# A change to a kernel

A Trainium2 kernel in raw Bass. Each change is traced through the code before it is run; then its result is given, and at the end why.

## The inputs

The reference program's inputs, by name, type and shape:

~~~text
x: float32 [6250, 256]
src: int32 [206250]
dst: int32 [206250]
L0_gnn_W_l: float32 [256, 256]
L0_gnn_b_l: float32 [256]
L0_gnn_W_r: float32 [256, 256]
L0_gnn_ln_gamma: float32 [256]
L0_gnn_ln_beta: float32 [256]
L0_ffn_gate_w: float32 [256, 16]
L0_ffn_gate_b: float32 [16]
L0_ffn_w1: float32 [16, 256, 512]
L0_ffn_b1: float32 [16, 512]
L0_ffn_w2: float32 [16, 512, 256]
L0_ffn_b2: float32 [16, 256]
L0_ffn_gamma: float32 [256]
L0_ffn_beta: float32 [256]
~~~

## The kernel

This version passes the check below. Parts that the changes do not touch are left out, as marked.

~~~python
from contextlib import ExitStack
import concourse.bass as bass
from concourse import mybir
F32 = mybir.dt.float32
I32 = mybir.dt.int32
ALU = mybir.AluOpType
ACT = mybir.ActivationFunctionType
AX = mybir.AxisListType
P = 128
EPS = 1e-5
class Tile:
    def __init__(self, i, c, unroll):
        self.i, self.c, self.unroll = i, c, unroll
        self.slot = c % 2
        self.n = unroll * i + c if isinstance(i, int) else i * unroll + c
    def __add__(self, k):
        return Tile(self.i, self.c + k, self.unroll)
    def inside(self, total):
        return not isinstance(self.i, int) or 0 <= self.n < total
    def slot_of(self, slots):
        return self.c % slots
    def uses(self, slots):
        assert self.unroll % slots == 0
        return self.i * (self.unroll // slots) + self.c // slots + 1
def pipelined(eng, total, before, after, step, unroll=2):
# ... lines 26 to 34 left out
def build(nc, x, src_t, dst_t, edges, heads, w_l, w_r, b_l, gamma1, beta1, gate_w, gate_b, w1, b1, w2, b2,
          gamma2, beta2, out):
    NODES, D = out.shape
    T = x.shape[0] // P
    CHUNKS = edges.shape[0]
    E, _, F = w1.shape
    KD, KF = D // P, F // P
    CPT = src_t.shape[1] // T
    MARGIN = 6
    RING, OHS = 11, 15
# ... lines 45 to 49 left out
    NI = -(-(CHUNKS + T - 1) // P) * P
# ... lines 51 to 53 left out
    assert T == B * NB and T % 2 == 1
    JPB = 3
    G0 = T // 2 + 1
    GROUPS = ((0, G0), (G0, T))
    JOBS = [-(-(2 * (b - a) * P + E * (P - 1)) // P) for a, b in GROUPS]
    JOB0 = (0, JOBS[0])
    MT = sum(JOBS)
    WITH_JOBS = T - JOBS[0] // JPB
    assert JOBS[0] == JPB * (T - WITH_JOBS) and WITH_JOBS % 2 == 1 and WITH_JOBS > G0 and JOBS[0] % 6 == 0
    LS, US = 3, 6
    LOOPED = G0 // US
    assert all(j > 6 + 12 * LOOPED for j in JOBS)
# ... lines 66 to 71 stand in the diff
    with ExitStack() as ctx:
        def sb(name, cols, dt=F32):
            return ctx.enter_context(nc.sbuf_tensor(name, [P, cols], dt))
        def sem(name):
# ... lines 76 to 120 stand in the diff
        starts = part(0, CHUNKS)
        head_i = pairs_f[:, 0:CHUNKS].bitcast(I32)
        chunk_no = pairs_f[:, CHUNKS:2 * CHUNKS]
        junk = pairs_f[:, 0:CHUNKS]
        cursor[0] = 0
        rows_g = part(0, 16 * RS)
        onehot_g = part(0, 16 * P)
        wl_sb = sb("wl_sb", KD * D)
        wr_sb = sb("wr_sb", KD * D)
        bl_sb = sb("bl_sb", D)
        g1_sb = sb("g1_sb", D)
        be1_sb = sb("be1_sb", D)
        gw_sb = sb("gw_sb", KD * E)
# ... lines 134 to 139 stand in the diff
        rel_now = sb("rel_now", 2 * CPT)
        flag_f, flag_i = sb("flag_f", 1), sb("flag_i", 1, I32)
        iota3 = sb("iota3", 3 * P)
        d_stat, d_mv, d_var, d_std, d_rstd = [sb(f"d_{n}", US * w) for n, w in
                                              (("stat", 6), ("mv", 2), ("var", 1), ("std", 1), ("rstd", 1))]
# ... lines 145 to 149 left out
        be2_sb = sb("be2_sb", D)
# ... lines 151 to 170 left out
        et_i = sb("et_i", MT, I32)
        turns = sem("turns")
        stage = [sem(f"stage{i}_done") for i in range(7)]
        heads_in, params_in, late_in = sem("heads_in"), sem("params_in"), sem("late_in")
        x_in = [sem(f"x_in{i}") for i in range(NB)]
        chunkno_ready, consts_ready, masks_ready, acc_zero = sem("chunkno_ready"), sem("consts_ready"), sem("masks_ready"), sem("acc_zero")
        chunk_ready, nt_ready = sem("chunk_ready"), sem("nt_ready")
        pairs_in, pairs_ready, tables_t = sem("pairs_in"), sem("pairs_ready"), sem("tables_t")
        tc_ready, ti_ready, ti_out, ti_in = sem("tc_ready"), sem("ti_ready"), sem("ti_out"), sem("ti_in")
        var_ready, std_ready, norm_ready = sem("var_ready"), sem("std_ready"), sem("norm_ready")
        xn_even, xn_odd, xn_out = sem("xn_even"), sem("xn_odd"), sem("xn_out")
        idx_ready, oh_ready, mm_done, acc_done = sem("idx_ready"), sem("oh_ready"), sem("mm_done"), sem("acc_done")
        rows_in = [sem(f"rows_in{k}") for k in range(16)]
        xs0_out = sem("xs0_out")
        tables_in, ok_ready, ok_summed = sem("tables_in"), sem("ok_ready"), sem("ok_summed")
        now_ready, ohe_ready, mme_done = sem("now_ready"), sem("ohe_ready"), sem("mme_done")
        rowse_in = [sem(f"rowse_in{k}") for k in range(RING)]
# ... lines 188 to 193 stand in the diff
        routed, sc_out = sem("routed"), sem("sc_out")
        job_in = [sem(f"job_in{k}") for k in range(LS)]
        y_out = [sem(f"y_out{k}") for k in range(2)]
        xt_done, xst_ready, h_done, ht_ready, y_done, y_ready = [sem(n) for n in (
            "xt_done", "xst_ready", "h_done", "ht_ready", "y_done", "y_ready")]
        dy_in = [sem(f"dy_in{k}") for k in range(US)]
        dy_used, dvar_ready, dstd_ready, do_ready, d_out = [sem(n) for n in ("dy_used", "dvar_ready", "dstd_ready", "do_ready", "d_out")]
        EVEN = (B + 1) // 2
        block = ctx.enter_context(nc.Block())
        def is_even(eng):
            return eng.If(eng.value_load(flag_i[0:1, 0:1], min_val=0, max_val=P) >= P)
        def turn(eng, s, value):
            if isinstance(value, int):
                if value > 0:
                    eng.wait_ge(s, value)
            else:
                eng.wait_ge(s, value)
                eng.sem_inc(turns, 1)
        def stage_end(eng, k):
            eng.drain().then_inc(stage[k], 1)
            eng.wait_ge(stage[k], 5)
        def cols(t, n, width):
            return t[:, bass.ds(n * width, width)] if not isinstance(n, int) else t[:, n * width:(n + 1) * width]
        def rows3(t, n):
            r = t[bass.ds(n * (B * P), B * P), :] if not isinstance(n, int) else t[n * B * P:(n + 1) * B * P, :]
            return r.rearrange("(t p) d -> p t d", p=P)
        def by_tile(a):
# ... lines 221 to 226 stand in the diff
                step(Tile(0, c, 12), c == start, False)
            with eng.Fori(0, LOOPED) as i:
                for c in range(12):
                    step(Tile(i, start + 6 + c, 12), False, False)
                    if others:
                        others(i, c)
            for c in range(start + 6 + 12 * LOOPED, end):
                step(Tile(0, c, 12), False, c == end - 1)
        @block.sync
        def _(sp):
            sp.dma_start(dst_i, dst_t).then_inc(heads_in, 16)
            for c in range(NB):
                sp.dma_start(by_tile(cols(xn, c, B * D)), rows3(x, c)).then_inc(x_in[c], 16)
            sp.dma_start(src_all, src_t).then_inc(tables_in, 16)
            for dst, src in ((g2_sb, gamma2), (be2_sb, beta2), (g1_sb, gamma1), (be1_sb, beta1)):
                sp.dma_start(dst[:, :], src.to_broadcast([P, D])).then_inc(params_in, 16)
            sp.dma_start(bl_sb[0:1, :], b_l).then_inc(params_in, 16)
            sp.dma_start(gb_sb[0:1, :], gate_b).then_inc(params_in, 16)
            for dst, src in ((wl_sb, w_l), (wr_sb, w_r), (gw_sb, gate_w)):
                sp.dma_start(dst[:, :].rearrange("p (k n) -> p k n", k=KD), src.rearrange("(k p) n -> p k n", p=P)).then_inc(params_in, 16)
            for c in range(NB):
                sp.wait_ge(xn_even, EVEN * (c + 1))
                sp.wait_ge(xn_odd, (B - EVEN) * (c + 1))
                sp.dma_start(rows3(xn_d, c), by_tile(cols(xn, c, B * D))).then_inc(xn_out, 16)
            sp.wait_ge(xn_out, 16 * NB)
# ... lines 252 to 257 stand in the diff
            def node_load(n):
                turn(sp, nt_done, n)
                turn(sp, s_ready, n)
                sp.dma_start(nxn[:, :], dram_rows(xn_d, n)).then_inc(node_in, 16)
# ... lines 262 to 282 stand in the diff
                sp.wait_ge(sc_out, 32 * b)
                for c in range(LS):
                    job_load(g, Tile(0, JOB0[g] + c, 12))
# ... lines 286 to 304 stand in the diff
                sp.dma_start(tt_d, item_ti[0:IC, :]).then_inc(ti_out, 16)
                sp.wait_ge(ti_out, 16)
                sp.dma_start(tile_of_item[0:1, :], tt_d.rearrange("(a j) p -> a (j p)", a=1)).then_inc(ti_in, 16)
                sp.wait_ge(ti_in, 16)
                stage_end(sp, 1)
# ... lines 310 to 335 stand in the diff
            stage_end(sp, 6)
        @block.gpsimd
        def _(pool):
            def count_up(t, pattern, base=0, channel_multiplier=0):
                return pool.iota(t, pattern=pattern, base=base, channel_multiplier=channel_multiplier, allow_small_or_imprecise_dtypes=True)
            count_up(first_node, [[P, T], [0, CPT]]).then_inc(consts_ready, 1)
            count_up(item_no[:, :], [[P, IC]], channel_multiplier=1).then_inc(consts_ready, 1)
            count_up(iota3[:, :], [[1, 3 * P]], base=-P).then_inc(consts_ready, 1)
            count_up(e_no[:, :], [[1, E]]).then_inc(consts_ready, 1)
            count_up(m_no[:, :], [[1, max(JOBS)]]).then_inc(consts_ready, 1)
# ... lines 346 to 355 left out
            def gather_tile(t):
                turn(pool, now_ready, 2 * t.n + 2)
                for j in range(CPT):
# ... lines 359 to 361 left out
                    pool.indirect_dma_start(rows[:, k * RS:k * RS + D], None, xn_d,
                                            bass.IndirectOffsetOnAxis(ap=src_now[:, at:at + 1], axis=0)).then_inc(rowse_in[k], 16)
            def scatter(g):
                pool.wait_ge(routed, g + 1)
# ... lines 366 to 380 left out
            with pool.Else():
                count_up(chunk_no, [[1, CHUNKS]]).then_inc(chunkno_ready, 1)
                pool.memset(acc[:, :], 0.0).then_inc(acc_zero, 1)
                pool.wait_ge(chunk_ready, 1)
                for j in range(IC):
                    pool.indirect_dma_start(pairs_i[:, j * 2 * P:(j + 1) * 2 * P], None, edges,
                                            bass.IndirectOffsetOnAxis(ap=item_ci[:, j:j + 1], axis=0)).then_inc(pairs_in, 16)
                pool.wait_ge(pairs_in, 16 * IC)
                stage_end(pool, 1)
                with pool.Fori(0, NI // 16) as g:
                    for q in range(4):
                        turn(pool, idx_ready, 4 * g + q + 1)
                        for k in range(4 * q, 4 * q + 4):
                            pool.indirect_dma_start(rows_g[:, k * RS:k * RS + D], None, xn_d,
                                                    bass.IndirectOffsetOnAxis(ap=src_stage[:, k:k + 1], axis=0)).then_inc(rows_in[k], 16)
# ... lines 396 to 400 left out
            for n in range(T):
# ... lines 402 to 404 left out
                if n >= US:
                    pool.wait_ge(dy_used, n - US + 1)
                for c, slot in enumerate((d_y1, d_y2)):
                    at = 2 * n + c
                    pool.indirect_dma_start(slot[:, k * D:(k + 1) * D], None, ys_d[n >= G0],
                                            bass.IndirectOffsetOnAxis(ap=pos_i[:, at:at + 1], axis=0)).then_inc(dy_in[k], 16)
            stage_end(pool, 6)
        @block.scalar
        def _(act):
# ... lines 414 to 416 left out
            with act.Fori(0, NB) as i:
                for k in range(EVEN, B):
                    n = B * i + k
                    act.activation(cols(xn, n, D), cols(xn, n, D), ACT.Identity,
                                   scale=cols(st["rstd"], n, 1), bias=cols(st["nmr"], n, 1)).then_inc(xn_odd, 1)
            stage_end(act, 0)
            def node_act(piece, n):
                if piece == "t":
                    turn(act, nt_done, n + 1)
                    act.activation(aggx_t[:, :], bank[2][:, :], ACT.Copy).then_inc(ntt_ready, 1)
                elif piece == "gelu":
                    turn(act, f_done, n + 1)
                    act.activation(f_s[:, :], bank[3][:, 0:D], ACT.Gelu).then_inc(gelu_done, 1)
# ... lines 430 to 432 left out
                elif piece == "std2":
                    turn(act, var2_ready, n + 1)
                    act.activation(nstd[:, :], nvar[:, :], ACT.Sqrt).then_inc(std2_ready, 1)
                elif piece == "keep":
# ... lines 437 to 451 stand in the diff
                act.wait_ge(diff_ready, g + 1)
                act.activation(ed[:, a:b], v2[:, a:b], ACT.Exp).then_inc(exp_ready, 1)
            NODE_PIECES = ("t", "gelu", "std1", "std2", "keep")
            WITH_JOB_PIECES = (("x", 0), ("relu", 0), ("x", 1), "t", ("relu", 1), "gelu", "std1", ("x", 2), "std2", ("relu", 2), "keep")
            def stage_tile(t):
                turn(act, mme_done, (t.n - 1) * PER_TILE)
                act.activation(src_now[:, t.slot * CPT:(t.slot + 1) * CPT], cols(src_all, t.n, CPT), ACT.Copy).then_inc(now_ready, 1)
                act.activation(rel_now[:, t.slot * CPT:(t.slot + 1) * CPT], cols(rel_all, t.n, CPT), ACT.Copy).then_inc(now_ready, 1)
            with is_even(act):
                stage_tile(Tile(0, 0, 2))
                stage_tile(Tile(0, 1, 2))
                with act.Fori(0, (WITH_JOBS - 1) // 2) as i:
                    for c in (1, 2):
                        t = Tile(i, c, 2)
                        stage_tile(t + 1)
# ... lines 467 to 472 stand in the diff
                    for piece in WITH_JOB_PIECES:
                        if isinstance(piece, str):
                            node_act(piece, t.n - 1)
                        else:
                            job_act(piece[0], jobs[piece[1]])
                with act.Fori(0, (T - WITH_JOBS) // 2 - 1) as i:
                    for c in range(2):
                        tile_step(Tile(i, WITH_JOBS + c, 2), [Tile(i, JPB * c + k, 2 * JPB) for k in range(JPB)], True)
                for c in range(2):
                    tile_step(Tile(0, T - 2 + c, 2), [Tile(0, JOBS[0] - (2 - c) * JPB + k, 2 * JPB) for k in range(JPB)], c == 0)
                for piece in NODE_PIECES:
                    node_act(piece, T - 1)
            with act.Else():
# ... lines 486 to 489 left out
                for j in range(IC):
                    act.activation(pairs_f[:, j * 2 * P + P:(j + 1) * 2 * P], pairs_i[:, j * 2 * P + P:(j + 1) * 2 * P],
                                   ACT.Identity, bias=item_nt[:, j:j + 1]).then_inc(pairs_ready, 1)
                act.wait_ge(tables_t, 2 * IC + 1)
                act.activation(item_ti[0:IC, :], bank[3][0:IC, 2 * P:3 * P], ACT.Copy).then_inc(ti_ready, 1)
                for b in range(0, IC, 4):
                    n = min(4, IC - b) * P
                    act.activation(item_src[:, b * P:b * P + n], bank[b // 4][:, 0:n], ACT.Copy)
                    act.activation(item_dst[:, b * P:b * P + n], bank[4 + b // 4][:, 0:n], ACT.Copy)
                stage_end(act, 1)
                with act.Fori(0, NI // 16) as g:
                    for q in range(4):
                        turn(act, mm_done, 16 * g + 4 * q + 4)
                        act.activation(src_stage[:, 4 * q:4 * q + 4], item_src[:, bass.ds(16 * g + 4 * q, 4)], ACT.Copy).then_inc(idx_ready, 1)
                stage_end(act, 2)
                with act.Fori(0, T) as n:
                    for piece in NODE_PIECES:
# ... lines 507 to 515 stand in the diff
                    act.activation(d_std[:, :], d_var[:, :], ACT.Sqrt).then_inc(dstd_ready, 1)
            dense_jobs(1, act, lambda job, first, last: [job_act("x", job), job_act("relu", job)], d_std_of)
            stage_end(act, 5)
            with act.Fori(LOOPED, T // US + 1) as block:
                d_std_of(block, 7)
            stage_end(act, 6)
        @block.tensor
        def _(pe):
            pe.wait_ge(masks_ready, 2)
            pe.wait_ge(ok_ready, 1)
            pe.matmul(bank[0][0:1, 0:1], ones[:, 0:1], flag_f[:, :], start=True, stop=True).then_inc(ok_summed, 1)
            pe.sem_inc(xst_ready, 1)
            pe.sem_inc(ht_ready, 1)
            stage_end(pe, 0)
            def node_pe(piece, n):
                if piece == "transpose":
# ... lines 532 to 535 left out
                    for k in range(KD):
                        ins = pe.transpose(bank[2][:, D + k * P:D + (k + 1) * P], nxn[:, k * P:(k + 1) * P], ident[:, :])
                    ins.then_inc(nt_done, 1)
                elif piece == "linear":
                    turn(pe, ntt_ready, n + 1)
                    f = bank[3][:, 0:D]
                    for k in range(KD):
                        pe.matmul(f, aggx_t[:, k * P:(k + 1) * P], wl_sb[:, k * D:(k + 1) * D], start=k == 0, stop=False)
                    for k in range(KD):
                        pe.matmul(f, aggx_t[:, D + k * P:D + (k + 1) * P], wr_sb[:, k * D:(k + 1) * D], start=False, stop=False)
                    pe.matmul(f, ones[0:1, :], bl_sb[0:1, :], start=False, stop=True).then_inc(f_done, 1)
                elif piece == "transpose2":
                    turn(pe, xn2_ready, n + 1)
                    for k in range(KD):
                        ins = pe.transpose(bank[4][:, k * P:(k + 1) * P], xn2_s[:, k * P:(k + 1) * P], ident[:, :])
                    ins.then_inc(xn2t_done, 1)
                elif piece == "gate":
                    turn(pe, xn2t_ready, n + 1)
                    g = bank[3][:, D:D + E]
# ... lines 555 to 564 stand in the diff
                    ins.then_inc(xt_done, 1)
                elif piece == "h":
                    turn(pe, xst_ready, job.n + 2)
                    turn(pe, ht_ready, job.n + 1)
                    for f in range(KF):
                        for d in range(KD):
                            ins = pe.matmul(bank[6][:, f * P:(f + 1) * P], w1_s[k][:, d * F + f * P:d * F + (f + 1) * P],
# ... lines 572 to 582 stand in the diff
                    job_pe("xt", job)
                job_pe("h", job)
                if not last:
                    job_pe("xt", job + 1)
                if not first:
                    job_pe("y", job + -1)
                if last:
                    job_pe("y", job)
            def route_pe(g):
                a, b = GROUPS[g]
                pe.wait_ge(both_ready, g + 1)
                for m, mask in enumerate((below, ones)):
                    pe.matmul(bank[5 + m][:, 0:(b - a) * E], mask[:, :], both[:, 0:(b - a) * E], start=True, stop=True).then_inc(counts_done, 1)
            JOB_AT = {0: ("xt", 0), 2: ("h", 0), 5: ("y", 0), 9: ("xt", 1), 12: ("h", 1), 16: ("y", 1), 19: ("xt", 2), 22: ("h", 2), 26: ("y", 2)}
            PE_AT = {10: "transpose", 13: "linear", 24: "transpose2", 28: "gate"}
            def sum_tile(t, first=False, jobs=None):
                for j in range(CPT):
# ... lines 600 to 604 left out
                    k = j % RING
                    turn(pe, rowse_in[k], (t.n * (CPT // RING) + j // RING + 1) * 16)
                    for m, side in enumerate(parts[j]):
                        at = (ends[j] - len(parts[j]) + m) % OHS
                        starts_here = (side == 1 and j == CPT - MARGIN) or (first and j == 0)
                        ends_here = side == -1 and j == MARGIN - 1
                        pe.matmul(bank[(t.slot + side) % 2][:, 0:DA], onehot[:, at * P:(at + 1) * P], rows[:, k * RS:k * RS + DA],
                                  start=starts_here, stop=ends_here).then_inc(mme_done, 1)
            with is_even(pe):
                sum_tile(Tile(0, 0, 2), first=True)
                with pe.Fori(0, (WITH_JOBS - 1) // 2) as i:
                    sum_tile(Tile(i, 1, 2))
# ... lines 617 to 622 stand in the diff
                for b in range(2):
                    pe.matmul(bank[b][:, 0:DA], zeros[:, 0:P], iota3[:, 0:DA], start=False, stop=True).then_inc(mme_done, 1)
                for piece in PE_AT.values():
                    node_pe(piece, T - 1)
            with pe.Else():
                pe.wait_ge(pairs_ready, 1 + IC)
                for j in range(IC):
                    pe.transpose(bank[j // 4][:, j % 4 * P:(j % 4 + 1) * P], pairs_f[:, j * 2 * P:j * 2 * P + P], ident[:, :]).then_inc(tables_t, 1)
                    pe.transpose(bank[4 + j // 4][:, j % 4 * P:(j % 4 + 1) * P], pairs_f[:, j * 2 * P + P:(j + 1) * 2 * P], ident[:, :]).then_inc(tables_t, 1)
                pe.wait_ge(tc_ready, 1)
                assert 12 < IC <= 14
                pe.transpose(bank[3][0:IC, 2 * P:3 * P], item_tc[:, :], ident[:, :]).then_inc(tables_t, 1)
                stage_end(pe, 1)
                pe.sem_inc(mm_done, 16)
                with pe.Fori(0, NI // 16) as g:
                    for k in range(16):
# ... lines 639 to 642 left out
                        pe.matmul(bank[k % 8][:, 0:DA], onehot_g[:, k * P:(k + 1) * P], rows_g[:, k * RS:k * RS + DA],
                                  start=True, stop=True).then_inc(mm_done, 1)
                stage_end(pe, 2)
                with pe.Fori(0, T) as n:
                    for piece in PE_AT.values():
                        node_pe(piece, n)
# ... lines 649 to 654 stand in the diff
            pe.wait_ge(routed, 2)
            dense_jobs(1, pe, dense_pe)
            stage_end(pe, 5)
            stage_end(pe, 6)
        @block.vector
        def _(dve):
            def then(_):
                dve.drain()
            def var_of(stat, mv, var):
                then(dve.bn_aggr(mv, stat))
                return dve.tensor_scalar(var, mv[:, 1:2], EPS, None, ALU.add)
# ... lines 666 to 687 left out
            then(dve.scalar_tensor_tensor(out=st["var"][:, :], in0=st["dif"][:, :], scalar=D / 4, in1=st["var"][:, :],
                                          op0=ALU.mult, op1=ALU.add))
            dve.tensor_scalar(st["var"][:, :], st["var"][:, :], 1.0 / D, EPS, ALU.mult, ALU.add).then_inc(var_ready, 1)
            dve.tensor_scalar(st["mean"][:, :], st["sum"][:, :], 0.5, None, ALU.mult)
            dve.wait_ge(std_ready, 1)
            then(dve.reciprocal(st["rstd"][:, :], st["std"][:, :]))
            then(dve.scalar_tensor_tensor(out=st["nmr"][:, :], in0=st["mean"][:, :], scalar=-1.0, in1=st["rstd"][:, :],
                                          op0=ALU.mult, op1=ALU.mult).then_inc(norm_ready, 1))
            with dve.Fori(0, NB) as i:
                for k in range(EVEN):
                    n = B * i + k
                    dve.tensor_scalar(cols(xn, n, D), cols(xn, n, D), cols(st["mean"], n, 1), cols(st["rstd"], n, 1),
                                      ALU.subtract, ALU.mult).then_inc(xn_even, 1)
            dve.sem_inc(y_ready, 1)
# ... lines 702 to 707 stand in the diff
            stage_end(dve, 0)
            def node_dve(piece, n, total=None):
                if piece == "s":
                    turn(dve, node_in, 32 * n + 32)
                    then(dve.tensor_tensor(s_s[:, :], nx[:, :], nxn[:, :], ALU.add).then_inc(s_ready, 1))
                    dve.tensor_tensor(s_s[:, :], s_s[:, :], be1_sb[:, :], ALU.add)
                elif piece == "mean":
                    then(dve.tensor_scalar(deg_s[:, :], total[:, D:DA], 1.0, None, ALU.max))
                    then(dve.reciprocal(deg_s[:, :], deg_s[:, :]))
                    dve.tensor_scalar(agg_s[:, :], total[:, 0:D], deg_s[:, :], None, ALU.mult).then_inc(agg_ready, 1)
# ... lines 718 to 721 left out
                elif piece == "x1":
                    turn(dve, std1_ready, n + 1)
                    then(dve.reciprocal(nrstd[:, :], nstd[:, :]))
                    then(dve.tensor_scalar(f_s[:, :], f_s[:, :], nmv[:, 0:1], nrstd[:, :], ALU.subtract, ALU.mult))
                    then(dve.tensor_tensor(f_s[:, :], f_s[:, :], g1_sb[:, :], ALU.mult))
                    then(dve.tensor_tensor(x1_s[:, :], f_s[:, :], s_s[:, :], ALU.add))
                    then(dve.bn_stats(nstat[:, :], x1_s[:, :]))
                    then(var_of(nstat[:, :], nmv[:, :], nvar[:, :]).then_inc(var2_ready, 1))
                elif piece == "xn2":
                    turn(dve, std2_ready, n + 1)
# ... lines 732 to 738 stand in the diff
                elif piece == "logits":
                    turn(dve, lg_done, n + 1)
                    dve.tensor_copy(cols(logits, n, E), bank[3][:, D:D + E]).then_inc(lg_ready, 1)
# ... lines 742 to 751 stand in the diff
                def te(x):
                    return x[:, 0:N].rearrange("p (t e) -> p t e", e=E)
                def over_e(x):
                    return x.rearrange("p (t a) -> p t a", a=1).to_broadcast([P, b - a, E])
                def over_t(x):
                    return x.rearrange("p (a e) -> p a e", a=1).to_broadcast([P, b - a, E])
                for lg, v, i, oh in ((logits[:, a * E:b * E], v1, i1, oh1), (lg2, v2, i2, oh2)):
                    v, i = v[:, a:b], i[:, a:b]
                    then(dve.tensor_reduce(out=v, in_=te(lg), axis=AX.X, op=ALU.max))
                    then(dve.tensor_tensor(te(eq), te(lg), over_e(v), ALU.is_equal))
                    then(dve.scalar_tensor_tensor(out=te(cand), in0=te(eq), scalar=-float(E), in1=over_t(e_no[:, :]), op0=ALU.mult, op1=ALU.add))
                    then(dve.tensor_reduce(out=i, in_=te(cand), axis=AX.X, op=ALU.min))
                    then(dve.tensor_tensor(te(oh), te(cand), over_e(i), ALU.is_equal))
                    if oh is oh1:
                        then(dve.scalar_tensor_tensor(out=lg2[:, 0:N], in0=oh[:, 0:N], scalar=-3.0e38, in1=lg, op0=ALU.mult, op1=ALU.add))
                dve.tensor_tensor(both[:, 0:N], oh1[:, 0:N], oh2[:, 0:N], ALU.add).then_inc(both_ready, 1)
# ... lines 768 to 798 left out
                dve.sem_inc(routed, 1)
            JOB_AT = {10: 0, 19: 1, 29: 2}
            def onehots_of(t, first=False, jobs=None):
                turn(dve, now_ready, 2 * t.n + 2)
                for j in range(CPT):
# ... lines 804 to 810 left out
                    for m, side in enumerate(parts[j]):
                        at = (ends[j] - len(parts[j]) + m) % OHS
                        dve.tensor_scalar(onehot[:, at * P:(at + 1) * P], iota3[:, (side + 1) * P:(side + 2) * P],
                                          rel_now[:, t.slot * CPT + j:t.slot * CPT + j + 1], None, ALU.is_equal).then_inc(ohe_ready, 1)
# ... lines 815 to 827 left out
            with dve.Else():
# ... lines 829 to 837 left out
                dve.tensor_scalar(item_nt[:, :], item_t[:, :], -float(P), None, ALU.mult).then_inc(nt_ready, 1)
# ... lines 839 to 843 left out
                dve.sem_inc(acc_done, 8)
# ... lines 845 to 850 left out
                def accumulate(q, item0):
                    _, tiles = nc.values_load_multi_w_load_instructions(
                        tile_of_item[0:1, bass.ds(item0, 4)], engines=(mybir.EngineType.DVE,), min_val=0, max_val=T - 1)
                    turn(dve, mm_done, item0 + 20)
                    for k in range(4):
                        a = acc[:, bass.ds(tiles[k] * DA, DA)]
                        dve.tensor_tensor(a, a, bank[4 * (q % 2) + k][:, 0:DA], ALU.add).then_inc(acc_done, 1)
# ... lines 858 to 873 left out
            def combine(block, k):
# ... lines 875 to 880 left out
                then(dve.scalar_tensor_tensor(out=o, in0=d_y2[:, k * D:(k + 1) * D], scalar=cols(p2, n, 1), in1=o, op0=ALU.mult, op1=ALU.add).then_inc(dy_used, 1))
                dve.bn_stats(d_stat[:, 6 * k:6 * k + 6], o)
            def variances(tiles):
# ... lines 884 to 887 left out
                dve.tensor_scalar(d_var[:, 0:tiles], d_mv[:, 0:2 * tiles].rearrange("p (b c) -> p b c", c=2)[:, :, 1], EPS, None, ALU.add).then_inc(dvar_ready, 1)
            def deviations(block):
                turn(dve, dstd_ready, block + 1)
                then(dve.reciprocal(d_rstd[:, :], d_std[:, :]))
            def results(block, ks, last):
                for k in ks:
# ... lines 894 to 904 stand in the diff
                elif c == US:
                    variances(US)
                elif c == 8:
                    deviations(block)
                    results(block, (0, 1), False)
                elif c == 9:
                    results(block, (2, 3), False)
                elif c == 10:
                    results(block, (4, 5), True)
            dense_jobs(1, dve, lambda job, first, last: job_dve(job), beside_jobs)
            stage_end(dve, 5)
            with dve.Fori(LOOPED, T // US) as block:
# ... lines 917 to 927 left out
def kernel(**inputs):
# ... lines 929 to 937 left out
    experts, _, f = a["L0_ffn_w1"].shape
# ... lines 939 to 943 left out
    edges = edges.reshape(2, -1, 128)
    src_t, dst_t = edges[0].T, edges[1].T
    edges = edges[:, :chunks].transpose(1, 0, 2)
    arrays = {
        "x": x, "src_t": src_t, "dst_t": dst_t,
        "edges": edges.reshape(chunks, 256),
        "heads": edges[:, 1, 0].reshape(1, chunks),
# ... lines 951 to 957 stand in the diff
    nc = bacc.Bacc("TRN2", target_bir_lowering=False, num_devices=1)
    arrays = {f"in_{name}": np.ascontiguousarray(v) for name, v in arrays.items()}
    args = [nc.dram_tensor(name, v.shape, mybir.dt.from_np(v.dtype), kind="ExternalInput").ap() for name, v in arrays.items()]
    out = nc.dram_tensor("out", (nodes, d), F32, kind="ExternalOutput").ap()
# ... lines 962 to 964 left out
~~~

## The check

Each version is built for the chip and then run in the instruction-level simulator with its race detector on. The run must end, and the outputs must be finite and agree with the reference within bounds. A version can fail by a data race, a semaphore race, a deadlock, NaN or inf, wrong values, a read of memory that it has not written, or a refusal by the build. The simulator fills memory that was never written with NaN and refuses most reads of bytes that still belong to an earlier tile.

## Change 1, to the kernel above

~~~diff
--- before.py
+++ after.py
@@ -66,6 +66,7 @@
     DA = D + 1
     RS = D + 4
     xn_d = nc.dram_tensor("xn_d", [T * P, D], F32).ap()
+    x1_d = nc.dram_tensor("x1_d", [T * P, D], F32).ap()
     xs_d = [nc.dram_tensor(f"xs{g}_d", [JOBS[g] * P, D], F32).ap() for g in range(2)]
     ys_d = [nc.dram_tensor(f"ys{g}_d", [JOBS[g] * P, D], F32).ap() for g in range(2)]
     tt_d = nc.dram_tensor("tt_d", [IC, P], I32).ap()
@@ -76,45 +77,45 @@
             return ctx.enter_context(nc.semaphore(name))
         bank = [ctx.enter_context(nc.psum_tensor(f"bank{i}", [P, 512], F32)) for i in range(8)]
         XN = T * D
-        WORK = T * DA + 3 * NI + 8
-        big = sb("big", 2 * XN + WORK)
+        WORK = 30810
+        big = sb("big", XN + WORK)
         xn2_all = big[:, 0:XN]
-        x1b_all = big[:, XN:2 * XN]
         cursor = [0]
         def part(base, cols):
             at = base + cursor[0]
             cursor[0] += cols
-            assert base + cursor[0] <= 2 * XN + WORK
+            assert base + cursor[0] <= (XN + WORK if base else XN)
             return big[:, at:at + cols]
         xn = xn2_all
+        cursor[0] = 0
+        rows = part(XN, RING * RS)
+        onehot = part(XN, OHS * P)
+        src_all = part(XN, T * CPT).bitcast(I32)
+        rel_all = part(XN, T * CPT)
+        w2_base = cursor[0]
         dst_i = part(XN, T * CPT).bitcast(I32)
         first_node = part(XN, T * CPT)
         inside_ = part(XN, T * CPT)
-        cursor[0] = 0
-        rows = part(2 * XN, RING * RS)
-        onehot = part(2 * XN, OHS * P)
-        src_all = part(2 * XN, T * CPT).bitcast(I32)
-        rel_all = part(2 * XN, T * CPT)
+        cursor[0] = w2_base
+        w2_sb = part(XN, E * KF * D)
         job_base = cursor[0]
-        w1_s = [part(2 * XN, KD * F) for _ in range(LS)]
-        w2_s = [part(2 * XN, KF * D) for _ in range(LS)]
-        b1_s = [part(2 * XN, KF) for _ in range(LS)]
-        b2_s = [part(2 * XN, D) for _ in range(LS)]
-        xs_s = [part(2 * XN, D) for _ in range(LS)]
-        xs_t = part(2 * XN, D)
-        h_t = [part(2 * XN, F) for _ in range(2)]
-        y_s = [part(2 * XN, D) for _ in range(2)]
+        w1_s = [part(XN, KD * F) for _ in range(LS)]
+        b2_s = [part(XN, D) for _ in range(LS)]
+        xs_s = [part(XN, D) for _ in range(LS)]
+        xs_t = part(XN, D)
+        h_t = [part(XN, F) for _ in range(2)]
+        y_s = [part(XN, D) for _ in range(2)]
         TE = G0 * E
         cursor[0] = job_base
-        eq, cand, oh1, oh2, lg2, both, cum, tot, inc, pos_all, prod = [part(2 * XN, TE) for _ in range(11)]
-        cmp_ = part(2 * XN, max(JOBS) * E)
+        eq, cand, oh1, oh2, lg2, both, cum, tot, inc, pos_all, prod = [part(XN, TE) for _ in range(11)]
+        cmp_ = part(XN, max(JOBS) * E)
         cursor[0] = 0
-        d_y1, d_y2, d_o = [part(2 * XN, US * D) for _ in range(3)]
+        d_y1, d_y2, d_o, d_x1 = [part(XN, US * D) for _ in range(4)]
         cursor[0] = 0
-        acc = part(2 * XN, T * DA)
-        tile_of_item = part(2 * XN, NI).bitcast(I32)
-        item_src = part(2 * XN, NI).bitcast(I32)
-        item_dst = part(2 * XN, NI + 8)
+        acc = part(XN, T * DA)
+        tile_of_item = part(XN, NI).bitcast(I32)
+        item_src = part(XN, NI).bitcast(I32)
+        item_dst = part(XN, NI + 8)
         cursor[0] = 0
         pairs_i = part(0, IC * 2 * P).bitcast(I32)
         pairs_f = part(0, IC * 2 * P)
@@ -134,6 +135,8 @@
         gb_sb = sb("gb_sb", E)
         logits = sb("logits", T * E)
         nx, nxn, agg_s, f_s, s_s, x1_s, xn2_s, xn2_t = [sb(f"node_{n}", D) for n in ("x", "xn", "agg", "f", "s", "x1", "xn2", "xn2_t")]
+        x1b_s = sb("node_x1b", D)
+        b1_sb = sb("b1_sb", E * KF)
         aggx_t = sb("node_aggx_t", 2 * D)
         deg_s, nstat, nmv, nvar, nstd, nrstd = sb("deg_s", 1), sb("nstat", 6), sb("nmv", 2), sb("nvar", 1), sb("nstd", 1), sb("nrstd", 1)
         src_now = sb("src_now", 2 * CPT, I32)
@@ -188,6 +191,7 @@
         node_in, s_ready, agg_ready, nt_done, ntt_ready = sem("node_in"), sem("s_ready"), sem("agg_ready"), sem("nt_done"), sem("ntt_ready")
         f_done, gelu_done, var1_ready, std1_ready, var2_ready, std2_ready = [sem(n) for n in (
             "f_done", "gelu_done", "var1_ready", "std1_ready", "var2_ready", "std2_ready")]
+        x1b_ready, x1b_out, w2_in, d_x1_in, d_x1_used = [sem(n) for n in ("x1b_ready", "x1b_out", "w2_in", "d_x1_in", "d_x1_used")]
         xn2_ready, xn2_kept, xn2t_done, xn2t_ready, lg_done, lg_ready = [sem(n) for n in (
             "xn2_ready", "xn2_kept", "xn2t_done", "xn2t_ready", "lg_done", "lg_ready")]
         diff_ready, exp_ready, both_ready, counts_done = sem("diff_ready"), sem("exp_ready"), sem("both_ready"), sem("counts_done")
@@ -221,6 +225,9 @@
             return a.rearrange("p (t d) -> p t d", d=D)
         def dram_rows(t, n, count=P):
             return t[bass.ds(n * P, count), :] if not isinstance(n, int) else t[n * P:n * P + count, :]
+        def expert_of(eng, job):
+            return eng.value_load(et_i[0:1, bass.ds(job.n, 1)] if not isinstance(job.n, int) else et_i[0:1, job.n:job.n + 1],
+                                  min_val=0, max_val=E - 1)
         def dense_jobs(g, eng, step, others=None):
             start, end = JOB0[g], JOB0[g] + JOBS[g]
             for c in range(start, start + 6):
@@ -252,6 +259,11 @@
             sp.wait_ge(tables_in, 16)
             sp.wait_ge(params_in, 16 * 9)
             stage_end(sp, 0)
+            sp.dma_start(b1_sb[:, :], b1).then_inc(w2_in, 16)
+            def w2_load():
+                for e in range(E):
+                    sp.dma_start(w2_sb.rearrange("p (e k h) -> p e k h", e=E, k=KF)[:, e],
+                                 w2.rearrange("e (k p) h -> p e k h", p=P)[:, e]).then_inc(w2_in, 16)
             for g in range(2):
                 sp.dma_start(xs_d[g].rearrange("(p m) d -> p m d", p=P),
                              zeros[:, :].rearrange("p (a d) -> p a d", a=1).to_broadcast([P, JOBS[g], D])).then_inc(xs0_out, 16)
@@ -262,21 +274,19 @@
                 sp.dma_start(nx[:, :], dram_rows(x, n)).then_inc(node_in, 16)
             def job_load(g, job):
                 k = job.slot_of(LS)
-                e = sp.value_load(et_i[0:1, bass.ds(job.n, 1)] if not isinstance(job.n, int) else et_i[0:1, job.n:job.n + 1],
-                                  min_val=0, max_val=E - 1)
+                e = expert_of(sp, job)
                 sp.dma_start(xs_s[k], dram_rows(xs_d[g], (job + -JOB0[g]).n)).then_inc(job_in[k], 16)
+                sp.dma_start(b2_s[k], b2[bass.ds(e, 1), :].to_broadcast([P, D])).then_inc(job_in[k], 16)
                 sp.dma_start(w1_s[k].rearrange("p (a k f) -> p a k f", a=1, k=KD),
                              w1[bass.ds(e, 1)].rearrange("e (k p) f -> p e k f", p=P)).then_inc(job_in[k], 16)
-                sp.dma_start(b1_s[k].rearrange("p (a k) -> p a k", a=1),
-                             b1[bass.ds(e, 1)].rearrange("e p k -> p e k")).then_inc(job_in[k], 16)
-                sp.dma_start(w2_s[k].rearrange("p (a k h) -> p a k h", a=1, k=KF),
-                             w2[bass.ds(e, 1)].rearrange("e (k p) h -> p e k h", p=P)).then_inc(job_in[k], 16)
-                sp.dma_start(b2_s[k], b2[bass.ds(e, 1), :].to_broadcast([P, D])).then_inc(job_in[k], 16)
             def job_step(g, job, load=True):
                 turn(sp, y_ready, job.n + 2)
                 if load:
                     job_load(g, job + LS)
                 sp.dma_start(dram_rows(ys_d[g], (job + -JOB0[g]).n), y_s[job.slot]).then_inc(y_out[job.slot], 16)
+            def x1_store(n):
+                turn(sp, x1b_ready, n + 1)
+                sp.dma_start(dram_rows(x1_d, n), x1b_s[:, :]).then_inc(x1b_out, 16)
             def jobs_start(g):
                 sp.wait_ge(routed, g + 1)
                 a, b = GROUPS[g]
@@ -286,19 +296,25 @@
             with is_even(sp):
                 sp.dma_start(nxn[:, :], dram_rows(xn_d, 0)).then_inc(node_in, 16)
                 sp.dma_start(nx[:, :], dram_rows(x, 0)).then_inc(node_in, 16)
-                with sp.Fori(1, WITH_JOBS) as n:
+                w2_load()
+                x1_store(0)
+                with sp.Fori(1, WITH_JOBS - 1) as n:
                     node_load(n)
+                    x1_store(n)
+                node_load(WITH_JOBS - 1)
                 jobs_start(0)
                 def tile_step(t, jobs, loads):
-                    job_step(0, jobs[0], loads)
+                    job_step(0, jobs[0], loads[0])
                     node_load(t.n)
-                    job_step(0, jobs[1], loads)
-                    job_step(0, jobs[2], loads)
+                    job_step(0, jobs[1], loads[0])
+                    job_step(0, jobs[2], loads[1])
+                    x1_store(t.n - 1)
                 with sp.Fori(0, (T - WITH_JOBS) // 2 - 1) as i:
                     for c in range(2):
-                        tile_step(Tile(i, WITH_JOBS + c, 2), [Tile(i, JPB * c + k, 2 * JPB) for k in range(JPB)], True)
+                        tile_step(Tile(i, WITH_JOBS + c, 2), [Tile(i, JPB * c + k, 2 * JPB) for k in range(JPB)], (True, True))
                 for c in range(2):
-                    tile_step(Tile(0, T - 2 + c, 2), [Tile(0, JOBS[0] - (2 - c) * JPB + k, 2 * JPB) for k in range(JPB)], c == 0)
+                    tile_step(Tile(0, T - 2 + c, 2), [Tile(0, JOBS[0] - (2 - c) * JPB + k, 2 * JPB) for k in range(JPB)], (c == 0, c == 0))
+                x1_store(T - 1)
             with sp.Else():
                 sp.dma_start(head_i, heads.to_broadcast([P, CHUNKS])).then_inc(heads_in, 16)
                 sp.wait_ge(ti_ready, 1)
@@ -310,26 +326,42 @@
                 stage_end(sp, 2)
                 sp.dma_start(nxn[:, :], dram_rows(xn_d, 0)).then_inc(node_in, 16)
                 sp.dma_start(nx[:, :], dram_rows(x, 0)).then_inc(node_in, 16)
+                x1_store(0)
                 with sp.Fori(1, T) as n:
                     node_load(n)
+                    x1_store(n)
                 stage_end(sp, 3)
+                w2_load()
                 jobs_start(0)
                 dense_jobs(0, sp, lambda job, first, last: job_step(0, job, (job + LS).inside(JOBS[0])))
             for k in range(2):
                 sp.wait_ge(y_out[k], 16 * (JOBS[0] // 2 + 1))
+            sp.wait_ge(x1b_out, 16 * (T + 1))
             stage_end(sp, 4)
             jobs_start(1)
+            def x1_load(block):
+                if not isinstance(block, int) or block > 0:
+                    turn(sp, d_x1_used, block)
+                sp.dma_start(by_tile(d_x1), x1_d[bass.ds(block * (US * P), US * P), :].rearrange("(t p) d -> p t d", p=P)).then_inc(d_x1_in, 16)
+            x1_load(0)
             def result_out(block, c):
                 if c == 11:
+                    x1_load(block + 1)
                     turn(sp, do_ready, block + 1)
                     sp.dma_start(out[bass.ds(block * (US * P), US * P), :].rearrange("(t p) d -> p t d", p=P), by_tile(d_o)).then_inc(d_out, 16)
             dense_jobs(1, sp, lambda job, first, last: job_step(1, job, (job + LS).inside(MT)), result_out)
             for k in range(2):
                 sp.wait_ge(y_out[k], 16 * ((MT + 1 - k) // 2 + 1))
             stage_end(sp, 5)
-            with sp.Fori(LOOPED, T // US) as block:
+            with sp.Fori(LOOPED, T // US - 1) as block:
+                x1_load(block + 1)
                 turn(sp, do_ready, block + 1)
                 sp.dma_start(out[bass.ds(block * (US * P), US * P), :].rearrange("(t p) d -> p t d", p=P), by_tile(d_o)).then_inc(d_out, 16)
+            last = T // US
+            sp.wait_ge(d_x1_used, last)
+            sp.dma_start(d_x1[:, 0:D], x1_d[(T - 1) * P:T * P, :]).then_inc(d_x1_in, 16)
+            sp.wait_ge(do_ready, last)
+            sp.dma_start(out[(last - 1) * US * P:last * US * P, :].rearrange("(t p) d -> p t d", p=P), by_tile(d_o)).then_inc(d_out, 16)
             sp.wait_ge(do_ready, T // US + 1)
             sp.dma_start(out[(T - 1) * P:NODES, :], d_o[0:NODES - (T - 1) * P, 0:D]).then_inc(d_out, 16)
             sp.wait_ge(d_out, 16 * (T // US + 2))
@@ -437,15 +469,15 @@
                     turn(act, xn2_ready, n + 1)
                     act.activation(cols(xn2_all, n, D), xn2_s[:, :], ACT.Copy).then_inc(xn2_kept, 1)
             def job_act(piece, job):
-                k = job.slot_of(LS)
                 if piece == "x":
                     turn(act, xt_done, job.n + 1)
                     act.activation(xs_t, bank[5][:, 0:D], ACT.Copy).then_inc(xst_ready, 1)
                 elif piece == "relu":
+                    e = expert_of(act, job)
                     turn(act, h_done, job.n + 1)
                     for f in range(KF):
                         ins = act.activation(h_t[job.slot][:, f * P:(f + 1) * P], bank[6][:, f * P:(f + 1) * P], ACT.Relu,
-                                             bias=b1_s[k][:, f:f + 1])
+                                             bias=b1_sb[:, bass.ds(e * KF + f, 1)])
                     ins.then_inc(ht_ready, 1)
             def route_act(g):
                 a, b = GROUPS[g]
@@ -467,6 +499,8 @@
                         for piece in NODE_PIECES:
                             node_act(piece, t.n - 1)
                 route_act(0)
+                act.wait_ge(routed, 1)
+                act.wait_ge(w2_in, 16 * (E + 1))
                 def tile_step(t, jobs, stage_next):
                     if stage_next:
                         stage_tile(t + 1)
@@ -507,9 +541,12 @@
                         node_act(piece, n)
                 stage_end(act, 3)
                 route_act(0)
+                act.wait_ge(routed, 1)
+                act.wait_ge(w2_in, 16 * (E + 1))
                 dense_jobs(0, act, lambda job, first, last: [job_act("x", job), job_act("relu", job)])
             stage_end(act, 4)
             route_act(1)
+            act.wait_ge(routed, 2)
             def d_std_of(block, c):
                 if c == 7:
                     turn(act, dvar_ready, block + 1)
@@ -555,10 +592,10 @@
                     for k in range(KD):
                         pe.matmul(g, xn2_t[:, k * P:(k + 1) * P], gw_sb[:, k * E:(k + 1) * E], start=k == 0, stop=False)
                     pe.matmul(g, ones[0:1, :], gb_sb[0:1, :], start=False, stop=True).then_inc(lg_done, 1)
-            def job_pe(piece, job, y_bank=7):
+            def job_pe(piece, job):
                 k = job.slot_of(LS)
                 if piece == "xt":
-                    turn(pe, job_in[k], 80 * job.uses(LS))
+                    turn(pe, job_in[k], 48 * job.uses(LS))
                     turn(pe, xst_ready, job.n + 1)
                     for d in range(KD):
                         ins = pe.transpose(bank[5][:, d * P:(d + 1) * P], xs_s[k][:, d * P:(d + 1) * P], ident[:, :])
@@ -572,11 +609,12 @@
                                             xs_t[:, d * P:(d + 1) * P], start=d == 0, stop=d == KD - 1)
                     ins.then_inc(h_done, 1)
                 elif piece == "y":
+                    e = expert_of(pe, job)
                     turn(pe, ht_ready, job.n + 2)
-                    turn(pe, y_ready, job.n + 1 if y_bank == 7 else job.n)
+                    turn(pe, y_ready, job.n + 1)
                     for f in range(KF):
-                        ins = pe.matmul(bank[y_bank][:, 0:D], h_t[job.slot][:, f * P:(f + 1) * P],
-                                        w2_s[k][:, f * D:(f + 1) * D], start=f == 0, stop=f == KF - 1)
+                        ins = pe.matmul(bank[7][:, 0:D], h_t[job.slot][:, f * P:(f + 1) * P],
+                                        w2_sb[:, bass.ds(e * (KF * D) + f * D, D)], start=f == 0, stop=f == KF - 1)
                     ins.then_inc(y_done, 1)
             def dense_pe(job, first, last):
                 if first:
@@ -617,6 +655,7 @@
                     sum_tile(Tile(i, 2, 2))
                 route_pe(0)
                 pe.wait_ge(routed, 1)
+                pe.wait_ge(w2_in, 16 * (E + 1))
                 with pe.Fori(0, (T - WITH_JOBS) // 2) as i:
                     for c in range(2):
                         sum_tile(Tile(i, WITH_JOBS + c, 2), jobs=[Tile(i, JPB * c + k, 2 * JPB) for k in range(JPB)])
@@ -649,6 +688,7 @@
                 stage_end(pe, 3)
                 route_pe(0)
                 pe.wait_ge(routed, 1)
+                pe.wait_ge(w2_in, 16 * (E + 1))
                 dense_jobs(0, pe, dense_pe)
             stage_end(pe, 4)
             route_pe(1)
@@ -702,6 +742,7 @@
             for k in range(2):
                 dve.sem_inc(y_out[k], 16)
             dve.sem_inc(d_out, 16)
+            dve.sem_inc(x1b_out, 16)
             dve.sem_inc(xn2_kept, 1)
             dve.wait_ge(ok_summed, 1)
             then(dve.tensor_copy(flag_i[0:1, :], bank[0][0:1, 0:1]))
@@ -732,7 +773,8 @@
                     turn(dve, xn2_kept, n + 1)
                     then(dve.reciprocal(nrstd[:, :], nstd[:, :]))
                     dve.tensor_scalar(xn2_s[:, :], x1_s[:, :], nmv[:, 0:1], nrstd[:, :], ALU.subtract, ALU.mult).then_inc(xn2_ready, 1)
-                    dve.tensor_tensor(cols(x1b_all, n, D), x1_s[:, :], be2_sb[:, :], ALU.add)
+                    turn(dve, x1b_out, 16 * n + 16)
+                    dve.tensor_tensor(x1b_s[:, :], x1_s[:, :], be2_sb[:, :], ALU.add).then_inc(x1b_ready, 1)
                 elif piece == "xn2t":
                     turn(dve, xn2t_done, n + 1)
                     dve.tensor_copy(xn2_t[:, :], bank[4][:, 0:D]).then_inc(xn2t_ready, 1)
@@ -742,10 +784,9 @@
             DVE_AT = {5: "s", 8: "mean", 17: "stats1", 20: "x1", 23: "xn2", 26: "xn2t", 31: "logits"}
             order = list(DVE_AT.values())
             def job_dve(job):
-                k = job.slot_of(LS)
                 turn(dve, y_done, job.n + 1)
                 turn(dve, y_out[job.slot], 16 * job.uses(2))
-                dve.tensor_tensor(y_s[job.slot], bank[7][:, 0:D], b2_s[k], ALU.add).then_inc(y_ready, 1)
+                dve.tensor_tensor(y_s[job.slot], bank[7][:, 0:D], b2_s[job.slot_of(LS)], ALU.add).then_inc(y_ready, 1)
             def route_dve(g):
                 a, b = GROUPS[g]
                 N = (b - a) * E
@@ -894,11 +935,13 @@
                     o = d_o[:, k * D:(k + 1) * D]
                     dve.scalar_tensor_tensor(out=o, in0=o, scalar=d_mv[:, 2 * k:2 * k + 1], in1=g2_sb[:, :], op0=ALU.subtract, op1=ALU.mult)
                 dve.drain()
+                turn(dve, d_x1_in, (block + 1) * 16)
                 for k in ks:
                     o = d_o[:, k * D:(k + 1) * D]
-                    ins = dve.scalar_tensor_tensor(out=o, in0=o, scalar=d_rstd[:, k:k + 1], in1=cols(x1b_all, block * US + k, D), op0=ALU.mult, op1=ALU.add)
+                    ins = dve.scalar_tensor_tensor(out=o, in0=o, scalar=d_rstd[:, k:k + 1], in1=d_x1[:, k * D:(k + 1) * D], op0=ALU.mult, op1=ALU.add)
                 if last:
                     ins.then_inc(do_ready, 1)
+                    dve.sem_inc(d_x1_used, 1)
             def beside_jobs(block, c):
                 if c < US:
                     combine(block, c)
@@ -951,7 +994,7 @@
         "w_l": a["L0_gnn_W_l"].T, "w_r": a["L0_gnn_W_r"].T, "b_l": a["L0_gnn_b_l"].reshape(1, d),
         "gamma1": a["L0_gnn_ln_gamma"].reshape(1, d), "beta1": a["L0_gnn_ln_beta"].reshape(1, d),
         "gate_w": a["L0_ffn_gate_w"], "gate_b": a["L0_ffn_gate_b"].reshape(1, experts),
-        "w1": a["L0_ffn_w1"], "b1": a["L0_ffn_b1"].reshape(experts, f // 128, 128).transpose(0, 2, 1),
+        "w1": a["L0_ffn_w1"], "b1": a["L0_ffn_b1"].reshape(experts, f // 128, 128).transpose(2, 0, 1).reshape(128, -1),
         "w2": a["L0_ffn_w2"], "b2": a["L0_ffn_b2"],
         "gamma2": a["L0_ffn_gamma"].reshape(1, d), "beta2": a["L0_ffn_beta"].reshape(1, d),
     }
~~~

### Trace

1. The diff, hunk by hunk.
- `x1_d` is a new DRAM tensor.
- `big` becomes `XN + WORK`, `WORK = 30810`; `x1b_all` goes. `w2_sb` (all experts) becomes resident over `dst_i`, `first_node`, `inside_`. `b1_s` and `w2_s` go, `d_x1` is new.
- `x1b_s` and `b1_sb` are new SBUF; `x1b_ready, x1b_out, w2_in, d_x1_in, d_x1_used` are new semaphores.
- `expert_of` is shared by three engines.
- SP: `w2_load`, three DMAs per job, `x1_store`, `x1_load`, a rewritten tail.
- ACT: dynamic bias from `b1_sb`, waits on `routed` and `w2_in`.
- PE: `job_in` threshold 48, dynamic `w2_sb`, `w2_in` waits.
- DVE: credit on `x1b_out`, `x1b_s` written, `results` reads `d_x1`.
- Host: `b1` is laid out as [128, E*KF].

2. Sizes. Bank slices suggest D=256 and F=512, so KD=2, KF=4, RS=260. `T // US` blocks plus one tile need T%6==1. T=49, E=16, CPT=33 meet the asserts: JOBS=(66, 64), WITH_JOBS=27, LOOPED=4. The left-out lines do not print these, so they are inferred. `w2_base` = 2860+1920+2*1617 = 8014, and `w2_sb` ends at 24398. The job buffers add 3072+768+768+256+1024+512 = 6400, giving 30798, below 30810. Route scratch ends at 24398+4400+1056 = 29854. Both fit. Growth over the old `big` is a few hundred words, and the remaining tensors are partly left out, so a full SBUF sum cannot be formed.

3. Does `w2_sb` destroy live data? The even path calls `w2_load()` after `stage_end(sp, 0)`; the printed setup buffers are filled before it, and `src_all`/`rel_all` lie below 8014. In the Else path `acc` occupies words 0..12593 and overlaps `w2_sb`, but `w2_load()` follows `stage_end(sp, 3)`. `d_x1` spans 4608..6144: it meets the `onehot` tail and `src_all`, dead after stage 4, and stays below 8014. No live overlap appears.

4. `w2_in`: one `b1` DMA and 16 expert DMAs give 272 = `16 * (E + 1)`. Waiting for the total means all have landed. ACT and PE wait for it in both branches. The host index p, e*KF+k matches `bass.ds(e * KF + f, 1)`, and `e * (KF * D) + f * D` matches the "(e k h)" view. An ACT bias in SBUF and a PE moving operand in SBUF are legal. `et_i` reads follow `wait_ge(routed, 1)` for group 0 and 2 for group 1 on ACT and PE.

5. Job ring: three DMAs of 16 give 48 per use, matching `48 * job.uses(LS)`. Slot k is reloaded after `y_ready` reaches job.n+2, when `xs_s`, `w1_s` and `b2_s` of that job have been read. This agrees.

6. Can SP and DVE lock on x1 stores? `x1b_out` begins with 16. Node 0 needs 16, node 1 needs 32 (store 0), node 48 needs 784 (48 stores plus credit). In the even path, store 0 precedes the loop. Trips n=1..25 load then store; node 26 is loaded without a store. Step t=27 stores 26, the last step stores 47, then `x1_store(T - 1)` stores 48. Node 0's xn2 runs in tile 1 at position 23, while node 1's data is needed only in tile 2, so store 0 before `node_load(1)` is harmless. In step 27, `job_step` waits for the DVE at position 29, later than xn2 at 23; store 26 is then issued before node 27's xn2 needs it. The end wait `16 * (T + 1)` = 800 = 16 + 49*16. No cycle.

7. Is `x1b_s` overwritten while the store reads it? The DVE waits for `x1b_out`, and the write carries `.then_inc(x1b_ready, 1)` on the engine instruction. Both directions are ordered. The later DRAM reads come after the 800 wait.

8. `x1_load` counts. Load 0 gives 16. Loop trips i=0..3 load 1..4; the tail `Fori(4, 7)` loads 5, 6, 7; the last tile is the ninth load, 144 in total. `results(block)` waits for `(block + 1) * 16`. Outputs: 8 blocks plus the final tile plus the credit give 160 = `16 * (T // US + 2)`. Counts close.

9. Is `d_x1` free when `x1_load(block + 1)` writes it? SP waits only for `turn(sp, d_x1_used, block)`, and its DMA is issued before `turn(sp, do_ready, block + 1)`. On the DVE the last readers are the two `scalar_tensor_tensor` for k=4 and 5 with `in1=d_x1[...]`. Then come `ins.then_inc(do_ready, 1)` and `dve.sem_inc(d_x1_used, 1)`. The first increment is tied to completion; the second is a separate instruction with no `dve.drain()` before it. The Trainium skill's PSUM page says that a sequencer-only instruction waits only for earlier instructions to be dispatched, and that an increment on one is no completion signal; a drain would be.

10. Trip i=0 by hand. At c=10 the DVE issues `results(0, (4, 5), True)`. Its `dve.drain()` precedes the k=4 and k=5 reads. `d_x1_used` can become 1 while the k=5 instruction still reads words 1280..1535 of `d_x1`. SP at c=11 passes `d_x1_used >= 1` and issues the DMA over all 1536 columns. `do_ready` would cover these reads, but SP tests it only afterwards. The earlier `results` calls are covered by the drain; the last pair is not. The same pattern recurs in the tail loop and at `sp.wait_ge(d_x1_used, last)`, where `d_x1[:, 0:D]` is k=0's slot, drained before the k=4, 5 reads.

11. Could another wait order it? The job waits in `job_step` (`y_ready`) concern earlier DVE instructions in program order at c=11. SP runs `step` and then `others`, so at c=11 it has waited for `y_ready` of the job at that position. The DVE runs `job_dve` for c=11 after `results` at c=10, and its `y_ready` increment rides on an engine instruction. In the loop this in-order completion may therefore cover the reads, since VectorE is a strict FIFO. In the tail `Fori(LOOPED, T // US - 1)` no such wait exists: block 4's `x1_load(5)` has only `d_x1_used`. There the race stays open.

12. Forecast: layout, counts and stores are consistent. The weakest access is the DMA into `d_x1`, released by an unattached `dve.sem_inc` while the last reads may be in flight, surely uncovered in the tail blocks. A race between that DMA write and the DVE read is expected; the remaining doubt is how the detector treats a bare `sem_inc`.

Verdict before the run: it fails with a data race (chance of passing: 30 in 100).

### Result

The version failed with a data race.

~~~text
RaceCondition: Single-core race (core 0)
WRITE(big) without proper synchronization with prior op READ(big) which is DVE instruction #3699, but this WRITE is only synchronized with DVE instructions through #3698. The current op is SDMA packets on HWDGE queue of SP (qSPDynamicHW) engines 0,1,2,3,4,5,6,7,8,9,10,11,12,13,14,15 (#720 on engine 0).
Prior Instruction I-16445 : DVE TensorScalarPtr out=[dt.float32@big_set+15616:[[43354, 128], [1, 256]]] in=[dt.float32@big_set+15616:[[43354, 128], [1, 256]], dt.float32@d_rstd_set:[[6, 128], [1, 1]], dt.float32@big_set+17152:[[43354, 128], [1, 256]]] op0=AluOpType.mult reverse0=False op1=AluOpType.add reverse1=False apply_transpose=False is_tensor_scalar_addr=False is_scalar_tensor_tensor=True is_tensor_tensor_scan=False negate_second_output=False 
Current Instruction I-2378 :  SP DMACopy out=[dt.float32@big_set+17152:[[43354, 128], [256, 6], [1, 256]], R64[SP_bcreg0_lo:SP_bcreg0_hi]] in=[dt.float32@x1_d_set:R[SP_tmp_2376][[256, 128], [32768, 6], [1, 256]], R64[SP_bcreg0_lo:SP_bcreg0_hi]] queue=qSPDynamicHW mode=Copy oob_is_err=True cce_op=AluOpType.bypass single_packet=False ant_dge_precooked=True  update:S[d_x1_in]+=16
~~~

## Trying a fix

Step 9 found it, step 11 the place. The message's READ of `big` at 17152 is k=0's `d_x1`, in #3699; `d_x1_used` covers only #3698. The tail, left out, likely reads all slots after one drain. A repair must tie `d_x1_used` to a drain.

~~~diff
--- before.py
+++ after.py
@@ -942,5 +942,5 @@
                 if last:
                     ins.then_inc(do_ready, 1)
-                    dve.sem_inc(d_x1_used, 1)
+                    dve.drain().then_inc(d_x1_used, 1)
             def beside_jobs(block, c):
                 if c < US:
~~~

The drain follows every `d_x1` read of the block, and its increment is what `x1_load` and `sp.wait_ge(d_x1_used, last)` count, so the load is ordered after all six slots. Each block still adds one to `d_x1_used`, `do_ready` stays where it was, and no buffer grows. No new cycle appears, since the drain waits only for earlier DVE work. The remaining doubt is a later fault hidden in the final tile or the `Else` path. Chance of passing: 87 in 100.

The patched version passed the check.

The pass confirms that an increment carried by `dve.drain()` orders the reload after the reads; the patched version was not run on a chip. The patch cures the fault and keeps every part of the change. The drain also stands in the job loop, where `y_ready` gave the order already. That the tail reads all slots after one drain was inferred, since those DVE lines are left out. "A repair must tie `d_x1_used` to a drain" is too strict: `do_ready` rides on the last read, so an SP wait on it before the reload would give the order too. The printed lines show no other place to mend.

## Why change 1 failed

The rule that decides it is on the Trainium skill's PSUM page: a sequencer-only increment waits for earlier instructions to be dispatched, not completed; on a drain it waits until the engine is idle.

The kernel before the change kept `x1b_all` resident and had no such reload.

A chip could compute wrong values: the increment can fire with reads still queued, and the DMA may overwrite the words before they are read. Not run on a chip.

The trace in hindsight. Steps 9 and 11 decided it: the unattached increment, and the tail loop without a job wait. Step 10 is false for the loop: "SP at c=11 passes `d_x1_used >= 1` and issues the DMA" while k=5 reads. At i=0, c=11 the job is 83, and `job_step` first waits for `y_ready` 85, which the DVE raises after those reads; step 11 corrected this.

Step 10's "`d_x1[:, 0:D]` is k=0's slot, drained before the k=4, 5 reads", said of the wait after the tail, likely fails too: the reported reader is k=0, undrained. What recurs in the tail loop is then the unattached increment, not the limit to the last pair: there the unprotected reads include k=0. Both parts rested on left-out lines.

Offsets and the row length 43354 confirm D=256 and T=49 of step 2. The two results settle step 12's doubt: the checker does not count a bare `sem_inc` as completion, and accepts an increment on a drain, as in the patched version.

To carry over. When a change adds a buffer that an engine reads and a DMA or another engine rewrites, check in each loop that the rewrite waits, directly or through an engine that waited, for an increment attached to the last reading instruction, to a later engine instruction (not a bare sequencer-only one such as `sem_inc`) of the same in-order engine, or to a drain after it or any instruction behind that drain. A tail loop may lack the other waits that give this order in the main loop.
